# A change to a kernel

A Trainium2 kernel in raw Bass. Each change is traced through the code before it is run; then its result is given, and at the end why.

## The inputs

From the reference program:

~~~python
kernel_name = 'mk_macaron_d2_jaxref_r8_16f5ef'
~~~

The reference program's inputs, by name, type and shape:

~~~text
L0_attn_x: float32 [2, 2048, 128]
L0_attn_ln_w: float32 [128]
L0_attn_ln_b: float32 [128]
L0_attn_in_proj_w: float32 [772, 128]
L0_attn_conv_w: float32 [512, 4]
L0_attn_conv_b: float32 [512]
L0_attn_dt_bias: float32 [4]
L0_attn_A_log: float32 [4]
L0_attn_D: float32 [4]
L0_attn_norm_w: float32 [256]
L0_attn_out_proj_w: float32 [128, 256]
L0_ffn_weight: float32 [128, 128]
L0_ffn_gate_w: float32 [8, 128]
L0_ffn_lora_U: float32 [8, 16, 128]
L0_ffn_lora_V: float32 [8, 128, 16]
L1_attn_Wq: float32 [128, 128]
L1_attn_bq: float32 [128]
L1_attn_Wk: float32 [128, 128]
L1_attn_bk: float32 [128]
L1_attn_Wv: float32 [128, 128]
L1_attn_bv: float32 [128]
L1_attn_Wp: float32 [128, 128]
L1_attn_bp: float32 [128]
L1_ffn_gate_w: float32 [8, 128]
L1_ffn_experts_gate_up: float32 [8, 352, 128]
L1_ffn_experts_down: float32 [8, 128, 176]
L1_ffn_shared_gate_w: float32 [352, 128]
L1_ffn_shared_up_w: float32 [352, 128]
L1_ffn_shared_down_w: float32 [128, 352]
L1_ffn_shared_expert_gate_w: float32 [1, 128]
~~~

## The kernel

This version passes the check below. Parts that the changes do not touch are left out, as marked.

~~~python
from contextlib import ExitStack
from itertools import accumulate
import numpy as np
import concourse.bass as bass
import concourse.mybir as mybir
from concourse.alu_op_type import AluOpType as ALU
ACT = mybir.ActivationFunctionType
F32 = mybir.dt.float32
BF16 = mybir.dt.bfloat16
U32 = mybir.dt.uint32
I32 = mybir.dt.int32
AX = mybir.AxisListType
P = 128
BATCH, SEQ, DM = 2, 2048, 128
TILES_PER_BLOCK = 4
T4 = range(TILES_PER_BLOCK)
BT = TILES_PER_BLOCK * P
NBLK = BATCH * SEQ // BT
BLK_PER_BATCH = SEQ // BT
E0, RANK = 8, 16
UG = E0 * RANK + E0
HEADS, HDIM, DSTATE, DCONV = 4, 64, 128, 4
DINNER = HEADS * HDIM
XBC_CHUNKS = (DINNER + 2 * DSTATE) // P
CH_B, CH_C = DINNER // P, DINNER // P + 1
HALO = DCONV - 1
CHUNKS = 3
PRES, KEPT = 2, 6
FOLDED = [(2, 3), (2, 3)]
TAPPED = [tuple(c for c in range(XBC_CHUNKS) if c not in folded) for folded in FOLDED]
# ... lines 31 to 34 left out
SCH = 3
SCW = -(-ISHARED // (2 * SCH)) * 2
GATES = E1 + 1
ROUNDS = 2
SIZES = (4, 4, 4, 2, 2)
GROUPS = range(len(SIZES))
START = [0, *accumulate(SIZES)]
GROUP_OF = [g for g in GROUPS for _ in range(SIZES[g])]
NT = [n * TILES_PER_BLOCK for n in SIZES]
MAXT = [(TOPK * n * P + E1 * (P - 1)) // P for n in NT]
PAIRS = [-(-n // 2) for n in MAXT]
PAIR0 = [0, *accumulate(PAIRS)]
PAIR_OF = [(g, t) for g in GROUPS for t in range(PAIRS[g])]
MOST_NT, MOST_T = max(NT), max(MAXT)
SXS = 6
FOURS0 = [0, *accumulate(TOPK * n for n in SIZES)]
SENT = DM + 2
EMPTY_ROWS = 15
SPARE = EMPTY_ROWS * P + 2
EMPTY_LOADS = [-(-n // EMPTY_ROWS) for n in MAXT]
AHEADS, ADIM = 16, 8
QKV = 3 * DM
VW = QKV + 1
ND = DM + AHEADS
FFN0_W = (P, DM, UG, DM)
PROJ_W = (XBC_CHUNKS * P, DINNER + HEADS, XBC_CHUNKS * DCONV, XBC_CHUNKS, 1, 1)
SCAN_W = (HEADS, HEADS, HEADS, DINNER // P, DINNER // P * DM, P, P)
GATES_W = (E1, GATES, E1 * E1, MOST_NT, MOST_T, TOPK * MOST_NT, EMPTY_ROWS, SCH * SCW, SCH * SCW, SCH * DM)
ATTN_W = (AHEADS, QKV, QKV, DM, DM)
EPS = 1e-5
ATANH = [2.0 / (2 * k + 1) for k in range(8)]
FIRST = [-6.0, 20.1, 58.2, 69.3, 100.4, 125.5, 150.6, 175.7]
MAMBA = [16.3, 41.4, 66.5, 91.6, 116.7, 141.8, 166.9, 192.0]
CHUNK_AT = [29.3, 29.3, 29.3, 29.3, 29.3, 29.3, 29.3, 29.3]
GAP = 4.9
TAP_STEP = -4.07
FOLD_AT = 35.0
FINISH_AT = [12.7, 12.7, 12.7, 12.7, 12.7, 12.7, 12.7, 12.7]
AGAIN = [3.26, 3.26, 3.26, 3.26, -3.7, 3.26, 3.26, 3.26]
GATED_AT = [25.2, 25.2, 25.2, 25.2, 25.2, 25.2, 25.2, 25.2]
SORTED_AT = [7.0, 7.0, 7.0, 7.0, 7.0]
PAIR_AT = [23.9, 23.9, 23.9, 23.9, 23.9]
PACE = 3.27
COMBINED_AT = [19.3, 19.3, 4.3, 4.3, 4.3]
KV_AT = [104.8, 147.8, 197.8, 141.8, 147.8, 135.8, 147.8, 150.8]
SECOND_AT = [176.0, 209.0, 208.0, 281.0, 431.0, 426.0, 545.0, 515.0]
GATED_AGAIN_AT = [37.0, 37.0, 37.0, 37.0, 47.0, 47.0, 47.0, 47.0]
TAPPED_BY = [sum(len(TAPPED[k // BLK_PER_BATCH]) for k in range(b)) for b in range(NBLK + 1)]
FOLDED_BY = [XBC_CHUNKS * b - n for b, n in enumerate(TAPPED_BY)]
CHUNK = [[t + at + GAP * j for j in T4] for t, at in zip(MAMBA, CHUNK_AT)]
FINISH = [t[3] + at for t, at in zip(CHUNK, FINISH_AT)]
FFN0 = sorted([(FIRST[b], 0, b) for b in range(NBLK)] + [(FINISH[b] + AGAIN[b], 1, b) for b in range(NBLK)])
SECOND = [175.7 + t for t in SECOND_AT]
GATED = [t + at for t, at in zip(FINISH + SECOND, GATED_AT + GATED_AGAIN_AT)]
SORTED = [GATED[START[g + 1] - 1] + SORTED_AT[g] for g in GROUPS]
SEND_AT = [150.0, 150.0, 150.0, 150.0, 150.0]
PAIR = [[SORTED[g] + PAIR_AT[g] + PACE * k for k in range(PAIRS[g])] for g in GROUPS]
COMBINED = [PAIR[g][-1] + COMBINED_AT[g] + 10.0 * (i - START[g]) for i, g in enumerate(GROUP_OF)]
KV = [COMBINED[b] + KV_AT[b] for b in range(4)] + [max(COMBINED[b] + KV_AT[b], SECOND[b - 4] + 16.0) for b in range(4, NBLK)]
FFN0_AT = {(again, b): i for i, (_, again, b) in enumerate(FFN0)}
SEMAPHORES = """
# ... lines 96 to 102 stand in the diff
sx0 sx1 sx2 sx3 sx4 sx5 e_tr e_xT e_gu e_silu e_h e_trh e_hT e_down e_y sent0 sent1 sent2 sent3 added c_add store
k_var k_rstd k_shift k_xn k_turn k_xT k_qkv k_bias k_sub k_exp k_k k_q k_ctx k_ctxsum k_cm
o_turn o_qT o_bias o_num o_div o_addq o_turn2 o_oT o_proj o_res
dve pool place
""".split()
WINDOW, COOLS, WARMS = 3.413, 0.57, 0.9
FILLED = 0.8
FILLER = 0.222
LATENCY, PE_LATENCY, TRANSFER, TABLE = 0.12, 0.25, 2.2, 1.3
ROWS, UNDER_WAY = 1.6, 4
LOADED = 200.0
class Signals:
    def __init__(self, sems):
        self.sems, self.times, self.step, self.began, self.now = sems, {n: [] for n in sems}, {}, 0.0, 0.0
        self.late, self.since, self.filled = LATENCY, 0.0, 0
    def up(self, name, by=1, late=None):
        self.step[name] = by
        self.times[name].append(self.now + (late or (self.late if by == 1 else TRANSFER)))
        return self.sems[name], by
    def when(self, name, value):
        if value < 1:
            return 0.0
        times, nth = self.times[name], -(-value // self.step.get(name, 1))
        return times[nth - 1] if nth <= len(times) else None
class Clock:
    def __init__(self):
        self.window, self.busy, self.speed = 0, 0.0, 0.5
# ... lines 130 to 145 left out
        self.engine, self.signals, self.seen = engine, signals, {}
    def wait_ge(self, name, value):
        if value > self.seen.get(name, 0):
            self.seen[name] = value
            assert self.signals.when(name, value) is not None or name == "const", (name, value)
            self.engine.wait_ge(self.signals.sems[name], value)
class Bank:
    def __init__(self, tile):
        self.tile, self.freed = tile, ("const", 0)
class Two:
    def __init__(self, tile, banks):
        self.tile, self.banks = tile, banks
    def frees(self, name, value):
        for bank in self.banks:
# ... lines 160 to 162 left out
        self.psum, self.signals, self.held = psum, signals, {}
        self.banks = [Bank(psum[:, n, :]) for n in range(8)]
    def free(self, n, begin=0.0):
        freed = [self.signals.when(*k.freed) for k in self.banks]
# ... lines 167 to 175 left out
    def tile(self, *key):
        return self.held[key].tile
# ... lines 178 to 180 left out
        before = {}
# ... lines 182 to 211 left out
        self.piece, self.before, self.done = piece, before, -1
# ... lines 213 to 221 left out
        self.banks = [(1 if name == "bank" else 2, n) for name, n in needs if name in ("bank", "two")]
# ... lines 223 to 241 left out
def build(nc, d, out):
    with ExitStack() as ctx:
        def sb(name, shape, dt=F32):
            return ctx.enter_context(nc.sbuf_tensor(name, shape, dt))
        def ring(name, shape, n=2, dt=F32):
            return [sb(f"{name}{i}", shape, dt) for i in range(n)]
        def turned(tiles):
            return [t[:, :, :].rearrange("p j c -> p (j c)") for t in tiles]
        S = Signals({name: ctx.enter_context(nc.semaphore(name)) for name in SEMAPHORES})
# ... lines 251 to 260 left out
        ident, w0, ug0, v0 = views(w_ffn0, *FFN0_W)
# ... lines 262 to 265 left out
        dt_bias, a_log, d_skip, norm_w, out_w, tri_incl, tri_strict = views(w_scan, *SCAN_W)
        out_w = rows_of(out_w, DINNER // P)
        w_gates = sb("w_gates", [P, sum(GATES_W)])
        first_key, gate1, below, tile_start, slot_tile, place, spare, sg_w, su_w, sd_w = views(w_gates, *GATES_W)
        below, sd_w, place = rows_of(below, E1), rows_of(sd_w, SCH), rows_of(place, TOPK)
        w_attn = sb("w_attn", [P, sum(ATTN_W)])
        head_mask, qkv_w, qkv_b, p_w, p_b = views(w_attn, *ATTN_W)
        a_exp = sb("a_exp", [P, HEADS])
        gu_w = sb("gu_w", [P, E1 * 2 * IEXP])
        d_w = sb("d_w", [IHALF, E1 * 2 * DM])
        banks = Banks(ctx.enter_context(nc.psum_tensor("psum", [P, 8, 512], F32)), S)
        LNW = 4 * 6 + 4 * 2 + 4 + 4 + 4
        f0_ln = ring("f0_ln", [P, LNW])
        f0_xn = ring("f0_xn", [P, 4, DM])
        f0_xT = turned(f0_xn)
        f0_ex = ring("f0_ex", [P, 2, 2, E0])
        f0_gg = ring("f0_gg", [P, 2, 2, E0])
        f0_mx = ring("f0_mx", [P, 3, 2, 2])
        f0_tg = ring("f0_tg", [P, 4, DM])
        f0_tT = turned(f0_tg)
        m_ln = ring("m_ln", [P, LNW + 4 + 4 + 4 + 4])
        m_xh = ring("m_xh", [P, HALO + BT])
        m_xb = [t[:, HALO:].rearrange("p (j c) -> p j c", j=4) for t in m_xh]
        m_xT = [t[:, HALO:] for t in m_xh]
        m_halo = ring("m_halo", [P, XBC_CHUNKS, HALO])
        m_pre = ring("m_pre", [P, HALO + BT], PRES)
        m_cv = ring("m_cv", [P, XBC_CHUNKS, BT])
        m_g = ring("m_g", [P, 4, DINNER])
# ... lines 294 to 302 stand in the diff
        m_gT = [t[:, :, :].rearrange("p j c -> p (j c)").rearrange("p (c t) -> p c t", t=BT) for t in m_g]
        state = ring("state", [P, DINNER])
        state_q = sb("state_q", [P, DINNER])
        g_ln = ring("g_ln", [P, LNW])
        g_xn = ring("g_xn", [P, 4, SENT], KEPT)
        g_xT = ring("g_xT", [P, BT])
        g_g = ring("g_g", [P, 4, 4 * E1 + 4])
        g_s = ring("g_s", [P, 8, 4])
        s_sg = ring("s_sg", [P, SCH, BT])
        r_chosen = ring("r_chosen", [P, TOPK, MOST_NT * E1])
        r_score = ring("r_score", [P, MOST_NT])
        r_any = ring("r_any", [P, (MOST_NT + 1) * E1], dt=BF16)
        r_slot = ring("r_slot", [P, TOPK, MOST_NT], dt=U32)
        r_expert = ring("r_expert", [P, MOST_T], dt=I32)
        r_before = sb("r_before", [P, 2, (MOST_NT + 1) * E1], BF16)
        r_rank = sb("r_rank", [P, MOST_NT * E1])
        r_e = sb("r_e", [P, 4, E1])
        r_ee = sb("r_ee", [P, max(MOST_NT, E1, MOST_T) * E1])
        r_st = sb("r_st", [P, 3, max(TOPK * MOST_NT, MOST_T)])
        e_sx = ring("e_sx", [P, 2, SENT], SXS)
        e_xT = [t[:, :, 0:DM] for t in e_sx]
        e_h = ring("e_h", [P, 2 * 2 * P])
        e_hT = e_h
        e_y = ring("e_y", [P, 2, DM], 4)
        c_ys = sb("c_ys", [P, 2, TILES_PER_BLOCK, TOPK, DM])
        c_y = [c_ys[:, n, :, :, :] for n in range(2)]
        unused = c_ys[:, :, :, :, :].rearrange("p n j k c -> p (n j k c)")[:, 0:EMPTY_ROWS * SENT]
        k_ln = ring("k_ln", [P, LNW])
        k_xn = ring("k_xn", [P, 4, DM])
        k_xT = turned(k_xn)
        k_qkv = ring("k_qkv", [P, 4, VW])
        k_st = sb("k_st", [P, 3, 4 * 2 * AHEADS])
        a_q = ring("a_q", [P, 4, DM], BLK_PER_BATCH)
        a_ctx = ring("a_ctx", [P, DM + 1])
        a_cm = ring("a_cm", [P, DM + AHEADS])
        fold_w = {c: a_q[n] for n, c in enumerate(SCALED)}
        o_di = ring("o_di", [P, 2, 2, AHEADS])
# ... lines 340 to 344 left out
        carried = lambda k: k - -(-k // (SEQ // P))
# ... lines 346 to 348 left out
        def heads(ap, h=HEADS):
            return ap.rearrange("p (h c) -> p h c", h=h)
        def per_head(ap):
            return ap.unsqueeze(2).broadcast_to([P, HEADS, HDIM])
# ... lines 353 to 373 left out
        def kept(b):
            return list(enumerate(TAPPED[b // BLK_PER_BATCH], TAPPED_BY[b]))
        def left(b, n):
            return 0 if b % BLK_PER_BATCH == 0 else TAPPED_BY[b - 1] + n + 1
        def folded(b):
            return list(enumerate(FOLDED[b // BLK_PER_BATCH], FOLDED_BY[b]))
# ... lines 380 to 384 left out
        def tensor_program(e, on):
# ... lines 386 to 391 left out
            def transposes(bank, src, n=4, rows=P):
                for j in range(n):
                    last = e.transpose(bank.tile[0:rows, j * P:(j + 1) * P], src(j), ident[:, :])
# ... lines 395 to 436 left out
            def mamba(b):
                T, s, first = MAMBA[b], b % 2, b % BLK_PER_BATCH == 0
                xT, cv, dtt = m_xT[s], m_cv[s], m_dt[s]
                dt3 = dtt[:, :, :].rearrange("p k (j h) -> p k j h", h=HEADS)
# ... lines 441 to 447 left out
                for j in T4:
                    yield T + 9.5 + j * 0.6, 0.43, ("bank", 1), ("m_z", 4 * b + j), ("w_proj", 16), ("m_xT", b + 1), ("m_out", b - 1), ("m_gated", 4 * b - 4)
# ... lines 450 to 454 left out
                    e.matmul(bank.tile[:, 0:DINNER + HEADS], xT[:, j * P:(j + 1) * P], zdt_w[:, :],
                             start=True, stop=True).then_inc(*S.up("m_z"))
                    bank.freed = ("m_dtraw", 4 * b + j + 1)
                for n, (k, c) in enumerate(kept(b)):
                    yield T + 12.0 + TAP_STEP * n, 0.86, ("bank", 1), ("m_xbc", k), ("m_Y", 4 * b - 4), ("m_conv", k + 1 - PRES)
                    bank = banks.take(("m_xbc", k))
                    on.wait_ge(*bank.freed)
                    e.matmul(bank.tile[:, :], xbc_w[:, c * P:(c + 1) * P], xT[:, :],
                             start=True, stop=True).then_inc(*S.up("m_xbc"))
                    bank.freed = ("m_tap", k + 1)
                for n, (k, c) in enumerate(folded(b)):
                    yield T + FOLD_AT + 3.6 * n, 3.43, ("bank", 1), ("w_fold", len(SCALED)), ("m_fold", k), ("m_cvf", k - 1)
                    bank = banks.take(("m_fold", k))
                    on.wait_ge(*bank.freed)
                    keep_busy(bank)
                    on.wait_ge("w_fold", len(SCALED))
                    for tap in range(DCONV):
                        last = e.matmul(bank.tile[:, :], fold_w[c][:, tap, :], m_xh[s][:, tap:tap + BT],
                                        start=(tap == 0), stop=(tap == DCONV - 1))
                    last.then_inc(*S.up("m_fold"))
                    bank.freed = ("m_cvf", k + 1)
                yield T + 20.0, 0.66, ("bank", 1), ("m_y", 4 * b - 4), ("w_scan", 16), ("const", 3), ("m_dta", b + 1)
                bank = banks.take(("m_sums", b))
                on.wait_ge(*bank.freed)
                keep_busy(bank)
                on.wait_ge("w_scan", 16)
                on.wait_ge("const", 3)
                on.wait_ge("m_dta", b + 1)
                n = 4 * HEADS
                e.matmul(bank.tile[:, 0:n], tri_incl[:, :], dtt[:, 9, :], start=True, stop=True)
                e.matmul(bank.tile[:, n:2 * n], tri_strict[:, :], dtt[:, 9, :], start=True, stop=True)
                e.matmul(bank.tile[:, 2 * n:3 * n], ones[:, :], dtt[:, 9, :],
                         start=True, stop=True).then_inc(*S.up("m_sums"))
                bank.freed = ("m_exps", b + 1)
                yield None
            def chunk(b, j):
                s, first = b % 2, b % BLK_PER_BATCH == 0
                cv = m_cv[s]
# ... lines 493 to 500 stand in the diff
                on.wait_ge("m_cv", TAPPED_BY[b + 1] - (CH_C in TAPPED[b // BLK_PER_BATCH]))
                on.wait_ge("m_cvf", FOLDED_BY[b + 1] - (CH_C in FOLDED[b // BLK_PER_BATCH]))
                transposes(bank, lambda c: cv[:, c, tok], 3).then_inc(*S.up("m_tr"))
                bank.freed = ("m_xt", k + 1)
                bank = banks.take(("m_G", k))
                on.wait_ge(*bank.freed)
                on.wait_ge("m_cv", TAPPED_BY[b + 1])
                on.wait_ge("m_cvf", FOLDED_BY[b + 1])
                e.matmul(bank.tile[:, 0:P], cv[:, CH_B, tok], cv[:, CH_C, tok],
                         start=True, stop=True).then_inc(*S.up("m_G"))
# ... lines 511 to 520 stand in the diff
                keep_busy(bank)
                on.wait_ge("m_xds", k + 1)
                e.matmul(bank.tile[:, 0:DINNER], ch[:, 2 * P:3 * P], ch[:, 6 * P:8 * P],
                         start=True, stop=True).then_inc(*S.up("m_S"))
                bank.freed = ("m_state", k + 1)
                yield (t + 4.5, 1.26, ("bank", 1), ("m_M", k + 1), ("m_xdt", k + 1),
                       ("m_state", 0 if first and j == 0 else k))
                bank = banks.take(("m_Y", k))
                on.wait_ge(*bank.freed)
                keep_busy(bank)
                if not (first and j == 0):
                    on.wait_ge("m_state", k)
                    e.matmul(bank.tile[:, DINNER:2 * DINNER], cv[:, CH_C, tok], state[(k + 1) % 2][:, :],
                             start=True, stop=True)
                on.wait_ge("m_M", k + 1)
                on.wait_ge("m_xdt", k + 1)
                for h in range(HEADS):
                    c = slice(h * HDIM, (h + 1) * HDIM)
                    last = e.matmul(bank.tile[:, c], m_et[k % 2][:, h, :],
                                    ch[:, 4 * P + h * HDIM:4 * P + (h + 1) * HDIM], start=True, stop=True)
                last.then_inc(*S.up("m_Y"))
                bank.freed = ("m_y", k + 1)
                yield None
            def finish(b):
                T, s = FINISH[b], b % 2
                for c in range(DINNER // P):
                    yield T + 0.5 * c, 0.43, ("bank", 1), ("m_gturn", 2 * b + c), ("m_gated", 4 * b + 4)
                    bank = banks.take(("m_gT", 2 * b + c))
                    on.wait_ge(*bank.freed)
                    keep_busy(bank)
                    on.wait_ge("m_gated", 4 * b + 4)
# ... lines 552 to 708 left out
            def attn_out(b):
# ... lines 710 to 717 left out
                bank.freed = ("o_qT", b + 1)
                yield T + 1.5, 0.96, ("two", 1), ("o_proj", b), ("o_qT", b + 1), ("k_cm", b // BLK_PER_BATCH + 1)
# ... lines 720 to 723 left out
                on.wait_ge("o_qT", b + 1)
                on.wait_ge("k_cm", b // BLK_PER_BATCH + 1)
                for j in T4:
                    last = e.matmul(two.banks[j // 2].tile[:, (j % 2) * ND:(j % 2 + 1) * ND], o_qT[:, j * P:(j + 1) * P],
# ... lines 728 to 736 left out
                bank.freed = ("o_oT", b + 1)
                yield T + 9.0, 0.88, ("bank", 1), ("o_oT", b + 1)
# ... lines 739 to 741 left out
                on.wait_ge("o_oT", b + 1)
                for j in T4:
                    last = e.matmul(bank.tile[:, j * P:(j + 1) * P], o_oT[:, j * P:(j + 1) * P], p_w[:, :],
# ... lines 745 to 753 left out
        def vector_program(e, on):
# ... lines 755 to 777 left out
            def ffn0(i):
# ... lines 779 to 794 left out
                wide = lambda ap: ap.unsqueeze(3).broadcast_to([P, 2, 2, E0])
# ... lines 796 to 808 left out
                for k in range(2):
                    last = e.tensor_tensor(f0_tg[s][:, 2 * k:2 * k + 2, :].rearrange("p j (e r) -> p j e r", r=RANK),
                                           ug[:, k, :, 0:E0 * RANK].rearrange("p j (e r) -> p j e r", r=RANK),
                                           gg[:, k, :, :].unsqueeze(3).broadcast_to([P, 2, E0, RANK]), ALU.mult)
# ... lines 813 to 818 left out
            def mamba(b):
                T, s, first, x = MAMBA[b], b % 2, b % BLK_PER_BATCH == 0, blk(b)
                dtt, cv, g, ex = m_dt[s], m_cv[s], m_g[s], m_ex[s]
                dt3 = dtt[:, :, :].rearrange("p k (j h) -> p k j h", h=HEADS)
                row = lambda k: dtt[:, k, :]
# ... lines 824 to 832 left out
                e.scalar_tensor_tensor(shifted, mv[:, :, 0].unsqueeze(1).broadcast_to([P, 2, 4]), -1.0, rstd, ALU.mult, ALU.mult)
                e.tensor_scalar(grown, rstd[:, 0, :], 1.0, None, ALU.add).then_inc(*S.up("m_shift"))
                for j in T4:
                    yield T + 11.0 + 0.6 * j, 0.16, ("m_dtraw", 4 * b + j), ("m_silu_z", 4 * b + j + 1), ("m_gated", 4 * b - 4), ("w_scan", 16)
                    on.wait_ge("w_scan", 16)
                    on.wait_ge("m_gated", 4 * b - 4)
                    on.wait_ge("m_silu_z", 4 * b + j + 1)
                    e.tensor_tensor(dt3[:, 0, j, :], banks.tile("m_z", 4 * b + j)[:, DINNER:DINNER + HEADS], dt_bias[:, :],
# ... lines 841 to 848 left out
                own(e.reciprocal(row(4), row(3)))
                settled()
                own(e.scalar_tensor_tensor(row(5), row(2), ATANH[7], row(4), ALU.mult, ALU.mult))
                settled()
                own(e.scalar_tensor_tensor(row(6), row(5), 1.0 / ATANH[7] ** 2, row(5), ALU.mult, ALU.mult))
                settled()
                own(e.scalar_tensor_tensor(row(7), row(6), ATANH[6] / ATANH[7], row(6), ALU.add, ALU.mult))
                settled()
                for k in (5, 4, 3, 2, 1):
                    own(e.scalar_tensor_tensor(row(7), row(7), ATANH[k] / ATANH[7], row(6), ALU.add, ALU.mult))
                    settled()
                own(e.scalar_tensor_tensor(row(7), row(7), ATANH[0] / ATANH[7], row(5), ALU.add, ALU.mult))
                settled()
                own(e.scalar_tensor_tensor(row(8), row(0), 0.0, row(7), ALU.max, ALU.add))
                settled()
                on.wait_ge("a_exp", 1)
                e.scalar_tensor_tensor(dt3[:, 9, :, :], dt3[:, 8, :, :], -1.0, a_exp[:, :].unsqueeze(1).broadcast_to([P, 4, HEADS]),
                                       ALU.mult, ALU.mult).then_inc(*S.up("m_dta"))
                for n, (k, c) in enumerate(kept(b)):
                    yield T + 15.0 + TAP_STEP * n, 2.5, ("m_conv", k), ("m_tap", k + 1), ("m_halo_in", k + 1)
                    pre = m_pre[k % PRES]
                    on.wait_ge("m_tap", k + 1)
                    on.wait_ge("m_halo_in", k + 1)
                    for tap in range(HALO):
                        v = e.scalar_tensor_tensor(cv[:, c, :], pre[:, tap:tap + BT], conv_w[:, c, tap:tap + 1], cv[:, c, :],
                                                   ALU.mult, ALU.add)
                        if tap < HALO - 1:
# ... lines 876 to 881 stand in the diff
                yield None
            def chunk(b, j):
                first, ex = b % BLK_PER_BATCH == 0, m_ex[b % 2]
                t, k = CHUNK[b][j], 4 * b + j
                hj = slice(j * HEADS, (j + 1) * HEADS)
                ch, et = m_ch[k % CHUNKS], m_et[k % 2]
                xt, gm, x_d = ch[:, 0:3 * P], ch[:, 3 * P:4 * P], ch[:, 8 * P:10 * P]
                old, new = state[(k + 1) % 2], state[k % 2]
                yield t + 1.0, 0.28, ("m_G", k + 1)
                on.wait_ge("m_G", k + 1)
                e.tensor_tensor(gm, banks.tile("m_G", k)[:, 0:P], tri_incl[:, :], ALU.mult).then_inc(*S.up("m_gm"))
                yield t + 2.5, 0.82, ("m_decay", k + 1), ("m_gm", k + 1)
                on.wait_ge("m_decay", k + 1)
                on.wait_ge("m_gm", k + 1)
                e.tensor_tensor(et[:, :, :], et[:, :, :], gm.unsqueeze(1).broadcast_to([P, HEADS, P]),
                                ALU.mult).then_inc(*S.up("m_M"))
                yield t + 5.0, 0.42, ("m_S", k + 1), ("m_Y", k), ("m_stateq", carried(k + 1))
                on.wait_ge("m_S", k + 1)
                on.wait_ge("m_Y", k)
                if first and j == 0:
                    on.wait_ge("m_stateq", carried(k))
                    e.tensor_copy(new[:, :], banks.tile("m_S", k)[:, 0:DINNER]).then_inc(*S.up("m_state"))
                else:
                    on.wait_ge("m_stateq", carried(k + 1))
                    e.tensor_tensor(new[:, :], state_q[:, :], banks.tile("m_S", k)[:, 0:DINNER],
                                    ALU.add).then_inc(*S.up("m_state"))
                yield t + 6.0, 1.27, ("m_Y", k + 1), ("m_dx", k + 1)
                ybank = banks.tile("m_Y", k)
                on.wait_ge("m_Y", k + 1)
                on.wait_ge("m_dx", k + 1)
                v = e.tensor_tensor(x_d, ybank[:, 0:DINNER], x_d, ALU.add)
                if not (first and j == 0):
                    own(v)
                    own(e.tensor_tensor(heads(xt[:, 0:DINNER]), heads(ybank[:, DINNER:2 * DINNER]),
                                        per_head(ex[:, 0, hj]), ALU.mult))
                    settled()
                    v = e.tensor_tensor(x_d, x_d, xt[:, 0:DINNER], ALU.add)
                v.then_inc(*S.up("m_y"))
                yield None
            def finish(b):
                T, s, x = FINISH[b], b % 2, blk(b)
                yield T + 5.0, 1.15, ("m_out", b + 1), ("m_rrms", b + 1), ("m_sum", b + 1)
                on.wait_ge("m_out", b + 1)
                on.wait_ge("m_rrms", b + 1)
                on.wait_ge("m_sum", b + 1)
                for j in T4:
# ... lines 928 to 931 left out
            def gates(i):
# ... lines 933 to 952 left out
                wide = lambda ap: ap.unsqueeze(2).broadcast_to([P, 4, E1])
                keys = first_key[:, :].unsqueeze(1).broadcast_to([P, 4, E1])
# ... lines 955 to 969 left out
                own(e.scalar_tensor_tensor(rest, chosen[0], -3.0e38, below, ALU.mult, ALU.add))
# ... lines 971 to 1008 left out
            def sort(g):
# ... lines 1010 to 1012 left out
                last_of = lambda ap, n: ap.unsqueeze(2).broadcast_to([P, ap.shape[1], n])
                among = lambda ap, n: ap.unsqueeze(1).broadcast_to([P, n, ap.shape[1]])
# ... lines 1015 to 1097 left out
            def attn_kv(b):
# ... lines 1099 to 1119 left out
                wide = lambda ap: ap.unsqueeze(3).broadcast_to([P, 4, ap.shape[2], ADIM])
# ... lines 1121 to 1125 left out
                yield (T + 14.0, 3.6, ("k_exp", b + 1), ("o_addq", b - BLK_PER_BATCH + 1),
                       ("o_turn", b - BLK_PER_BATCH + 1), ("m_fold", FOLDED_BY[NBLK]))
# ... lines 1128 to 1136 left out
                on.wait_ge("m_fold", FOLDED_BY[NBLK])
# ... lines 1138 to 1147 left out
                if nth == BLK_PER_BATCH - 1:
                    on.wait_ge("k_ctxsum", b + 1)
                    own(e.tensor_tensor(cm[:, 0:DM].rearrange("p (h c) -> p h c", c=ADIM),
                                        ctx_t[:, 0:DM].rearrange("p (h c) -> p h c", c=ADIM),
                                        head_mask[:, :].unsqueeze(2).broadcast_to([P, AHEADS, ADIM]), ALU.mult))
# ... lines 1153 to 1155 left out
            def attn_out(b):
# ... lines 1157 to 1164 left out
                on.wait_ge("m_Y", 4 * NBLK)
                for k in range(2):
                    last = e.tensor_tensor(o[:, 2 * k:2 * k + 2, :].rearrange("p j (h c) -> p j h c", c=ADIM),
                                           nd[:, k, :, 0:DM].rearrange("p j (h c) -> p j h c", c=ADIM),
                                           di[:, k, :, :].unsqueeze(3).broadcast_to([P, 2, AHEADS, ADIM]), ALU.mult)
# ... lines 1170 to 1183 left out
        def scalar_program(e, on):
            def normalise(dst, src, t, done):
                _, _, _, rstd, shifted = ln_parts(t)
                for j in T4:
                    last = e.activation(dst[:, j, :], src[:, j, :], ACT.Identity, scale=rstd[:, j:j + 1],
                                        bias=shifted[:, j:j + 1])
# ... lines 1190 to 1192 left out
            def ffn0(i):
# ... lines 1194 to 1202 left out
                yield T + 7.2, 0.23, "exp", ("f0_sub", i + 1)
                on.wait_ge("f0_sub", i + 1)
                ex = f0_ex[s][:, :, :, :]
                e.activation(ex, ex, ACT.Exp).then_inc(*S.up("f0_exp"))
# ... lines 1207 to 1210 left out
            def mamba(b):
                T, s, x = MAMBA[b], b % 2, blk(b)
                dtt, cv, g, ex = m_dt[s], m_cv[s], m_g[s], m_ex[s]
                _, _, rstd, shifted, _ = m_ln_parts(m_ln[s])
                yield T + 3.0, 1.65, ("m_shift", b + 1), ("m_xbc", TAPPED_BY[max(b - 1, 0)]), ("m_fold", FOLDED_BY[max(b - 1, 0)])
                on.wait_ge("m_shift", b + 1)
                on.wait_ge("m_xbc", TAPPED_BY[max(b - 1, 0)])
                on.wait_ge("m_fold", FOLDED_BY[max(b - 1, 0)])
                for j in T4:
                    last = e.activation(m_xb[s][:, j, :], x[:, j, :], ACT.Identity, scale=rstd[:, 1, j:j + 1],
                                        bias=shifted[:, 1, j:j + 1])
                last.then_inc(*S.up("m_xn"))
                yield (T + 8.7, 1.0, ("w_proj", 16), ("m_turn", b + 1), ("m_out", b - 1), ("const", 3), ("m_fold", FOLDED_BY[b]))
                on.wait_ge("w_proj", 16)
                on.wait_ge("m_turn", b + 1)
                on.wait_ge("m_fold", FOLDED_BY[b])
                if FOLDED[b // BLK_PER_BATCH] and b % BLK_PER_BATCH == 0:
                    on.wait_ge("const", 3)
                    e.activation(m_xh[s][:, 0:HALO], ones[:, 0:HALO], ACT.Copy, scale=0.0)
                if FOLDED[b // BLK_PER_BATCH] and b % BLK_PER_BATCH < BLK_PER_BATCH - 1:
                    e.activation(m_xh[1 - s][:, 0:HALO], banks.tile("m_x", b)[:, BT - HALO:], ACT.Identity, scale=ln_w[:, 0:1],
                                 bias=ln_b[:, 0:1])
                e.activation(m_xT[s][:, :], banks.tile("m_x", b)[:, :], ACT.Identity, scale=ln_w[:, 0:1],
                             bias=ln_b[:, 0:1]).then_inc(*S.up("m_xT"))
                for j in T4:
                    yield T + 10.2 + 0.6 * j, 0.38, "silu", ("m_silu_z", 4 * b + j), ("m_z", 4 * b + j + 1), ("m_out", b - 1)
                    on.wait_ge("m_out", b - 1)
                    on.wait_ge("m_z", 4 * b + j + 1)
                    e.activation(g[:, j, :], banks.tile("m_z", 4 * b + j)[:, 0:DINNER], ACT.Silu).then_inc(*S.up("m_silu_z"))
                for n, (k, c) in enumerate(kept(b)):
                    pre = m_pre[k % PRES]
                    yield (T + 12.5 + TAP_STEP * n, 1.3, ("m_tap", k), ("m_xbc", k + 1), ("m_conv", k + 1 - PRES), ("m_halo_out", k + 1 - PRES),
                           ("m_Y", 4 * b - 4))
                    bank = banks.tile("m_xbc", k)
                    on.wait_ge("m_xbc", k + 1)
                    on.wait_ge("m_conv", k + 1 - PRES)
                    on.wait_ge("m_halo_out", k + 1 - PRES)
                    e.activation(pre[:, HALO:HALO + BT], bank[:, :], ACT.Copy)
# ... lines 1249 to 1256 stand in the diff
                             ACT.Exp).then_inc(*S.up("m_exps"))
                yield None
            def residual(b):
                x = blk(b)
                _, _, _, shifted, grown = m_ln_parts(m_ln[b % 2])
                yield MAMBA[b] + 25.0, 1.65, ("m_xn", b + 1)
                on.wait_ge("m_xn", b + 1)
                for j in T4:
                    last = e.activation(x[:, j, :], x[:, j, :], ACT.Identity, scale=grown[:, j:j + 1],
                                        bias=shifted[:, 0, j:j + 1])
                last.then_inc(*S.up("m_sum"))
                yield None
            def softplus(b):
                dtt = m_dt[b % 2]
                yield MAMBA[b] + 13.6, 0.21, "exp", ("m_neg", b + 1)
                on.wait_ge("m_neg", b + 1)
                e.activation(dtt[:, 2, :], dtt[:, 1, :], ACT.Exp).then_inc(*S.up("m_spexp"))
                yield None
            def folds(b, k, c):
                cv = m_cv[b % 2]
                yield MAMBA[b] + 17.0, 0.7, "silu", ("m_fold", k + 1), ("m_Y", 4 * b - 4)
                on.wait_ge("m_fold", k + 1)
                on.wait_ge("m_Y", 4 * b - 4)
                e.activation(cv[:, c, :], banks.tile("m_fold", k)[:, :], ACT.Silu, bias=conv_b[:, c:c + 1]).then_inc(*S.up("m_cvf"))
                yield None
            def conv(b, n, k, c):
                cv = m_cv[b % 2]
                yield MAMBA[b] + (17.5 + TAP_STEP * n if n < 3 else 23.0), 0.63, "silu", ("m_conv", k + 1)
                on.wait_ge("m_conv", k + 1)
                e.activation(cv[:, c, :], cv[:, c, :], ACT.Silu).then_inc(*S.up("m_cv"))
                yield None
# ... lines 1288 to 1300 stand in the diff
                on.wait_ge("m_res", b - 1)
                on.wait_ge("m_sq", k)
                e.activation(m_sq[:, :], g[:, j, :], ACT.Square, accum_out=m_rs[s][:, 0, j:j + 1]).then_inc(*S.up("m_sq"))
                yield None
            def finish(b):
                T, s = FINISH[b], b % 2
                for c in range(DINNER // P):
                    k = 2 * b + c
                    yield T + 0.8 + 0.5 * c, 0.69, ("m_gT", k), ("m_gturn", 2 * b + 2), ("m_sq", 4 * b + 4)
                    on.wait_ge("m_gturn", 2 * b + 2)
                    on.wait_ge("m_sq", 4 * b + 4)
                    e.activation(m_gT[s][:, c, :], banks.tile("m_gT", k)[:, :], ACT.Copy,
                                 scale=norm_w[:, c:c + 1]).then_inc(*S.up("m_gT"))
                yield None
            def gates(i):
                T, s, b = GATED[i], i % 2, i % NBLK
                yield T + 3.0, 1.65, ("g_shift", i + 1), *given_out(i)
                for signal in given_out(i):
                    on.wait_ge(*signal)
                on.wait_ge("g_shift", i + 1)
                normalise(g_xn[i % KEPT][:, :, 0:DM], blk(b), g_ln[s], "g_xn")
                yield T + 4.7, 0.6, ("g_turn", i + 1), ("s_up", SCH * (i - 1))
                on.wait_ge("g_turn", i + 1)
                on.wait_ge("s_up", SCH * (i - 1))
                copy(g_xT[s][:, :], banks.tile("g_x", i)[:, :], "g_xT")
                yield T + 7.2, 0.29, "exp", ("g_sub", i + 1), ("s_res", i - 1)
                logits = banks.tile("g_logits", i)[:, 0:4 * GATES].rearrange("p (j e) -> p j e", e=GATES)
                on.wait_ge("g_sub", i + 1)
                on.wait_ge("s_res", i - 1)
                e.activation(g_s[s][:, 6, :], logits[:, :, E1], ACT.Exp, scale=-1.0).then_inc(*S.up("g_sgexp"))
                e.activation(g_g[s][:, 0, :], g_g[s][:, 0, :], ACT.Exp).then_inc(*S.up("g_exp"))
# ... lines 1332 to 1338 left out
            def experts(g, t):
# ... lines 1340 to 1355 left out
                for j in range(m):
                    last = e.activation(e_y[k % 4][:, j, :], banks.tile("e_y", k)[:, j * P:(j + 1) * P], ACT.Copy,
                                        scale=e_sx[k % SXS][:, j, DM + 1:DM + 2])
                last.then_inc(*S.up("e_y"))
                yield None
            def attn_kv(b):
# ... lines 1362 to 1369 left out
                yield T + 13.0, 1.06, "exp", ("k_sub", b + 1)
                qk = k_qkv[s][:, :, 0:2 * DM]
                on.wait_ge("k_sub", b + 1)
                e.activation(qk, qk, ACT.Exp).then_inc(*S.up("k_exp"))
                yield None
            def attn_out(b):
# ... lines 1376 to 1379 left out
                on.wait_ge("m_Y", 4 * NBLK)
                copy(o_qT[:, :], banks.tile("o_q", b)[:, :], "o_qT")
                yield T + 8.2, 0.6, ("o_turn2", b + 1)
                on.wait_ge("o_turn2", b + 1)
                copy(o_oT[:, :], banks.tile("o_o", b)[:, :], "o_oT")
                yield None
            def decays():
                yield MAMBA[0] + 3.5, 0.1, "exp", ("w_scan", 16)
                on.wait_ge("w_scan", 16)
                e.activation(a_exp[:, :], a_log[:, :], ACT.Exp).then_inc(*S.up("a_exp"))
# ... lines 1390 to 1400 left out
        def gpsimd_program(e, on):
# ... lines 1402 to 1410 left out
            def mamba(b):
                T, s, first, x = MAMBA[b], b % 2, b % BLK_PER_BATCH == 0, blk(b)
                dtt, ex, g, rs = m_dt[s], m_ex[s], m_g[s], m_rs[s]
                _, veps, rstd, _, _ = m_ln_parts(m_ln[s])
                yield T + 2.0, 1.64, ("m_var", b + 1)
                on.wait_ge("m_var", b + 1)
                on.wait_ge("const", 1)
                e.tensor_tensor(rstd, veps, neghalf[:, :].unsqueeze(1).broadcast_to([P, 2, 4]), ALU.pow).then_inc(*S.up("m_rstd"))
                for n, (k, c) in enumerate(kept(b)):
                    pre = m_pre[k % PRES]
                    yield T + 11.5 + TAP_STEP * n, 0.19, ("m_halo_in", k), ("m_conv", k + 1 - PRES), ("m_halo_out", k + 1 - PRES), ("m_halo_out", left(b, n))
                    on.wait_ge("m_conv", k + 1 - PRES)
                    on.wait_ge("m_halo_out", k + 1 - PRES)
                    on.wait_ge("m_halo_out", left(b, n))
                    if first:
                        e.memset(pre[:, 0:HALO], 0.0).then_inc(*S.up("m_halo_in"))
                    else:
                        e.tensor_copy(pre[:, 0:HALO], m_halo[(b + 1) % 2][:, c, :]).then_inc(*S.up("m_halo_in"))
                yield None
            def halo(b, n, k, c):
                yield MAMBA[b] + 14.5 + TAP_STEP * n, 0.19, ("m_tap", k + 1), ("m_halo_in", k + 1)
                on.wait_ge("m_tap", k + 1)
                on.wait_ge("m_halo_in", k + 1)
                e.tensor_copy(m_halo[b % 2][:, c, :], m_pre[k % PRES][:, BT:BT + HALO]).then_inc(*S.up("m_halo_out"))
                yield None
            def chunk(b, j):
                first = b % BLK_PER_BATCH == 0
                dtt, ex, g = m_dt[b % 2], m_ex[b % 2], m_g[b % 2]
                t, k = CHUNK[b][j], 4 * b + j
                hj = slice(j * HEADS, (j + 1) * HEADS)
# ... lines 1441 to 1451 stand in the diff
                e.tensor_tensor(heads(x_dt), xh, per_head(dtt[:, 8, hj]), ALU.mult).then_inc(*S.up("m_xdt"))
                on.wait_ge("m_dtr", b + 1)
                e.tensor_tensor(heads(x_dtr), xh, per_head(dtt[:, 10, hj]), ALU.mult).then_inc(*S.up("m_xds"))
                e.tensor_tensor(heads(x_d), xh, per_head(d_skip[:, :]), ALU.mult).then_inc(*S.up("m_dx"))
                if not (first and j == 0):
                    yield t + 4.2, 0.57, ("m_state", k), ("m_exps", b + 1)
                    on.wait_ge("m_state", k)
                    on.wait_ge("m_exps", b + 1)
                    e.tensor_tensor(heads(state_q[:, :]), heads(state[(k + 1) % 2][:, :]), per_head(ex[:, 2, hj]),
                                    ALU.mult).then_inc(*S.up("m_stateq"))
                yield t + 9.0, 0.69, ("m_y", k + 1), ("m_silu_z", k + 1)
                on.wait_ge("m_y", k + 1)
                on.wait_ge("m_silu_z", k + 1)
                e.tensor_tensor(g[:, j, :], ch[:, 8 * P:10 * P], g[:, j, :], ALU.mult).then_inc(*S.up("m_gated"))
                yield None
            def finish(b):
                T, rs = FINISH[b], m_rs[b % 2]
                yield T + 0.5, 1.29, ("m_sq", 4 * b + 4), ("m_res", b - 1)
                on.wait_ge("m_sq", 4 * b + 4)
                on.wait_ge("m_res", b - 1)
                e.tensor_scalar(rs[:, 1, :], rs[:, 0, :], 1.0 / DINNER, EPS, ALU.mult, ALU.add).then_inc(*S.up("pool"))
                on.wait_ge("pool", b + 1)
                e.tensor_tensor(rs[:, 2, :], rs[:, 1, :], neghalf[:, :], ALU.pow).then_inc(*S.up("m_rrms"))
                yield None
            def gates(i):
                yield GATED[i] + 2.0, 1.02, ("g_var", i + 1)
                on.wait_ge("g_var", i + 1)
# ... lines 1479 to 1524 left out
            def attn_out(b):
# ... lines 1526 to 1529 left out
                e.tensor_tensor(x, x, p_b[:, :].unsqueeze(1).broadcast_to([P, 4, DM]), ALU.add).then_inc(*S.up("o_bias"))
# ... lines 1531 to 1549 left out
            def tri_cast():
                yield MAMBA[0] + 1.0, 0.55, ("w_scan", 16)
                on.wait_ge("w_scan", 16)
                e.tensor_copy(tri_b[:, :], tri_incl[:, :]).then_inc(*S.up("const"))
                yield None
            def taps():
                for c in SCALED:
                    yield MAMBA[0] + 2.0, 1.15, ("w_proj", 16), ("w_taps", 16 * len(SCALED))
                    on.wait_ge("w_proj", 16)
                    on.wait_ge("w_taps", 16 * len(SCALED))
                    e.tensor_tensor(fold_w[c][:, :, :], fold_w[c][:, :, :],
                                    xbc_w[:, c * P:(c + 1) * P].unsqueeze(1).broadcast_to([P, DCONV, P]),
                                    ALU.mult).then_inc(*S.up("w_fold"))
# ... lines 1563 to 1569 left out
        def sync_program(e, on):
# ... lines 1571 to 1583 left out
            for n, c in enumerate(SCALED):
                issued(256)
                e.dma_start(fold_w[c][:, :, :], d["taps"][:, n, :, :]).then_inc(*S.up("w_taps", 16))
# ... lines 1587 to 1644 left out
def every_row(a):
    return np.broadcast_to(np.asarray(a, np.float32).reshape(1, -1), (P, np.size(a)))
# ... lines 1647 to 1699 left out
~~~

## The check

Each version is built for the chip and then run in the instruction-level simulator with its race detector on. The run must end, and the outputs must be finite and agree with the reference within bounds. A version can fail by a data race, a semaphore race, a deadlock, NaN or inf, wrong values, a read of memory that it has not written, or a refusal by the build. The simulator fills memory that was never written with NaN and refuses most reads of bytes that still belong to an earlier tile.

## Change 1, to the kernel above

~~~diff
--- before.py
+++ after.py
@@ -96,7 +96,7 @@
 in0 in1 in2 in3 x4 w_ffn0 w_proj w_scan w_gates w_late const a_exp
 f0_var f0_rstd f0_shift f0_xn f0_turn f0_xT f0_ug f0_sub f0_exp f0_tg f0_tgT f0_tT f0_out f0_res
 m_var m_rstd m_shift m_xn m_sum m_turn m_xT m_z m_silu_z m_dtraw m_neg m_spexp m_dta m_sums m_exps m_dtr
-w_taps w_fold m_fold m_cvf m_xbc m_tap m_halo_in m_halo_out m_conv m_cv m_seg m_tr m_G m_xt m_gm m_D m_decay m_xdt m_xds m_dx m_M m_S m_Y
+w_taps w_fold m_fold m_cvf m_xbc m_tap m_halo_in m_halo_out m_conv m_cv m_run m_apart m_tr m_G m_xt m_gm m_D m_decay m_xdt m_xds m_dx m_M m_S m_Y
 m_state m_stateq m_y m_gated m_sq m_rrms m_gturn m_gT m_out m_res
 g_var g_rstd g_shift g_xn g_turn g_xT g_logits g_sub g_sgexp g_exp g_any g_weight g_score s_gate s_up s_silu s_h s_down s_res
 r_before r_rank r_free r_slot r_expert empty zeros scatter0 scatter1
@@ -294,9 +294,9 @@
         m_dt = ring("m_dt", [P, 11, 4 * HEADS])
         m_ex = ring("m_ex", [P, 3, 4 * HEADS])
         m_rs = ring("m_rs", [P, 3, 4])
-        m_seg = ring("m_seg", [P, HEADS, P])
-        m_et = m_seg
-        o_qT, o_oT = (t[:, :, :].rearrange("p h t -> p (h t)") for t in m_seg)
+        m_et = ring("m_et", [P, HEADS, P])
+        m_run = ring("m_run", [P, 4 * HEADS])
+        o_qT, o_oT = (t[:, :, :].rearrange("p h t -> p (h t)") for t in m_et)
         o_o = o_oT.rearrange("p (j c) -> p j c", c=DM)
         m_ch = ring("m_ch", [P, 10 * P], CHUNKS)
         m_sq = sb("m_sq", [P, DINNER])
@@ -493,8 +493,8 @@
                 t, k = CHUNK[b][j], 4 * b + j
                 tok = slice(j * P, (j + 1) * P)
                 ch = m_ch[k % CHUNKS]
-                yield (t, 1.4, ("bank", 3), ("m_gated", k + 1 - CHUNKS), ("m_cv", TAPPED_BY[b + 1]), ("m_cvf", FOLDED_BY[b + 1]),
-                       ("m_seg", k + 1))
+                yield (t, 0.98, ("bank", 3), ("m_gated", k + 1 - CHUNKS), ("m_cv", TAPPED_BY[b + 1]), ("m_cvf", FOLDED_BY[b + 1]),
+                       ("m_run", b + 1))
                 bank = banks.take(("m_tr", k))
                 on.wait_ge(*bank.freed)
                 keep_busy(bank)
@@ -511,10 +511,11 @@
                 bank.freed = ("m_gm", k + 1)
                 bank = banks.take(("m_D", k))
                 on.wait_ge(*bank.freed)
-                on.wait_ge("m_seg", k + 1)
-                e.matmul(bank.tile[:, :], tri_strict[:, :], m_seg[k % 2][:, :, :].rearrange("p h t -> p (h t)"),
-                         start=True, stop=True).then_inc(*S.up("m_D"))
-                bank.freed = ("m_decay", k + 1)
+                on.wait_ge("m_run", b + 1)
+                for h in range(HEADS):
+                    last = e.transpose(bank.tile[:, h * P:(h + 1) * P], m_run[s][:, j * HEADS + h:j * HEADS + h + 1].broadcast_to([P, P]), ident[:, :])
+                last.then_inc(*S.up("m_D"))
+                bank.freed = ("m_apart", k + 1)
                 yield t + 4.0, 0.43, ("bank", 1), ("m_xds", k + 1)
                 bank = banks.take(("m_S", k))
                 on.wait_ge(*bank.freed)
@@ -876,6 +877,10 @@
                             own(v)
                             settled()
                     v.then_inc(*S.up("m_conv"))
+                yield T + 22.9, 0.2, ("m_sums", b + 1), ("m_Y", 4 * b - 4)
+                on.wait_ge("m_sums", b + 1)
+                on.wait_ge("m_Y", 4 * b - 4)
+                e.tensor_scalar(m_run[s][:, :], banks.tile("m_sums", b)[:, 0:4 * HEADS], 1.0, None, ALU.mult).then_inc(*S.up("m_run"))
                 yield T + 23.6, 0.23, ("m_exps", b + 1)
                 on.wait_ge("m_exps", b + 1)
                 e.tensor_tensor(row(10), row(8), ex[:, 1, :], ALU.mult).then_inc(*S.up("m_dtr"))
@@ -1249,8 +1254,8 @@
                     on.wait_ge("m_Y", 4 * b - 4)
                     e.activation(cv[:, c, :], bank[:, :], ACT.Identity, scale=conv_w[:, c, HALO:HALO + 1],
                                  bias=conv_b[:, c:c + 1]).then_inc(*S.up("m_tap"))
-                yield T + 23.2, 0.21, "exp", ("m_sums", b + 1), ("m_y", 4 * b - 4), ("m_stateq", carried(4 * b - 4))
-                on.wait_ge("m_sums", b + 1)
+                yield T + 23.2, 0.21, "exp", ("m_run", b + 1), ("m_y", 4 * b - 4), ("m_stateq", carried(4 * b - 4))
+                on.wait_ge("m_run", b + 1)
                 on.wait_ge("m_y", 4 * b - 4)
                 on.wait_ge("m_stateq", carried(4 * b - 4))
                 e.activation(ex[:, :, :], banks.tile("m_sums", b)[:, 0:12 * HEADS].rearrange("p (k n) -> p k n", k=3),
@@ -1288,13 +1293,18 @@
             def chunk(b, j):
                 s, g = b % 2, m_g[b % 2]
                 t, k = CHUNK[b][j], 4 * b + j
-                yield t + 1.0, 1.1, "exp", ("m_tr", k + 1), ("m_gated", k + 1 - CHUNKS), ("m_D", k + 1)
+                yield t + 1.0, 2.0, "exp", ("m_tr", k + 1), ("m_gated", k + 1 - CHUNKS), ("m_D", k + 1), ("m_Y", k - 1)
                 on.wait_ge("m_tr", k + 1)
                 on.wait_ge("m_gated", k + 1 - CHUNKS)
                 copy(m_ch[k % CHUNKS][:, 0:3 * P], banks.tile("m_tr", k)[:, 0:3 * P], "m_xt")
                 on.wait_ge("m_D", k + 1)
-                e.activation(m_et[k % 2][:, :, :], banks.tile("m_D", k)[:, :].rearrange("p (h t) -> p h t", h=HEADS),
-                             ACT.Exp).then_inc(*S.up("m_decay"))
+                on.wait_ge("m_Y", k - 1)
+                for h in range(HEADS):
+                    last = e.activation(m_et[k % 2][:, h, :], banks.tile("m_D", k)[:, h * P:(h + 1) * P], ACT.Relu, scale=-1.0,
+                                        bias=m_run[s][:, j * HEADS + h:j * HEADS + h + 1])
+                last.then_inc(*S.up("m_apart"))
+                on.wait_ge("m_apart", k + 1)
+                e.activation(m_et[k % 2][:, :, :], m_et[k % 2][:, :, :], ACT.Exp, scale=-1.0).then_inc(*S.up("m_decay"))
                 yield t + 10.0, 0.4, ("m_gated", k + 1), ("m_rrms", b - 1), ("m_res", b - 1), ("m_sq", k)
                 on.wait_ge("m_gated", k + 1)
                 on.wait_ge("m_rrms", b - 1)
@@ -1441,11 +1451,6 @@
                 ch = m_ch[k % CHUNKS]
                 xh = heads(ch[:, 0:DINNER])
                 x_dt, x_dtr, x_d = (ch[:, (4 + 2 * n) * P:(6 + 2 * n) * P] for n in range(3))
-                yield t - 1.2, 1.0, ("m_dta", b + 1), ("m_Y", k - 1)
-                on.wait_ge("m_dta", b + 1)
-                on.wait_ge("m_Y", k - 1)
-                e.tensor_tensor(m_seg[k % 2][:, :, :], tri_incl[:, :].unsqueeze(1).broadcast_to([P, HEADS, P]),
-                                dtt[:, 9, hj].unsqueeze(2).broadcast_to([P, HEADS, P]), ALU.mult).then_inc(*S.up("m_seg"))
                 yield t + 1.5, 1.73, ("m_xt", k + 1), ("m_gated", k + 1 - CHUNKS), ("m_dtr", b + 1)
                 on.wait_ge("m_xt", k + 1)
                 on.wait_ge("m_gated", k + 1 - CHUNKS)
~~~

### Trace

1. The hunks, in order.
- Semaphores: `m_seg` goes, `m_run` and `m_apart` come.
- SBUF: `m_et` becomes its own ring [P, 4, 128]; new ring `m_run` [P, 16] fp32; `o_qT`, `o_oT` alias `m_et`.
- Tensor `chunk` yield: needs `("m_run", b + 1)` in place of `("m_seg", k + 1)`.
- Tensor `chunk`: bank `m_D` is filled by four transposes of a broadcast column of `m_run[s]`; it is freed by `m_apart`.
- Vector `mamba`: a new `tensor_scalar` copies columns 0:16 of bank `m_sums` to `m_run[s]`.
- Scalar `mamba`: the Exp of `m_sums` waits on `m_run` in place of `m_sums`.
- Scalar `chunk`: four Relu activations from `m_D` into `m_et[k % 2]`, a wait on `m_apart`, then an Exp in place.
- GpSimd `chunk`: the `m_seg` product and its two waits go.

2. Values. Let a be `dtt[:, 9, :]`, which is -dt·exp(a_log), never positive. From `ex[:, 0]` scaling the carried output, `tri_incl` as lhsT gives the inclusive sum cs[t], so `tri_incl[p, t]` is 1 for p ≤ t; `tri_strict` gives the remainder, 1 for p > s. The old D[s, h, t] was the sum of a over s < p ≤ t: cs[t] - cs[s] for t > s, else 0.
New: column j·4+h of `m_run` holds cs for tile j, head h, matching `hj` and the "(j h)" layout. Broadcast, in[p, c] = cs[p]; transposed, out[c, p] = cs[p], so partition s, column t holds cs[t]. Relu(-cs[t] + cs[s]) is cs[s] - cs[t] for t > s and 0 for t ≤ s. Exp with scale -1 gives exp(cs[t] - cs[s]) or 1. This equals the old decay, never exceeds 1, and differs only by fp32 rounding of a difference of sums.

3. Do Vector and Scalar meet on bank `m_sums`? The Trainium skill's "PSUM — Partial Sum Buffer" warns that two engines on one bank collide even when both only read. Vector reads after `on.wait_ge("m_sums", b + 1)` and increments `m_run`; Scalar's Exp now has `on.wait_ge("m_run", b + 1)`. For b = 0: `m_sums` 1, `m_run` 1, `m_exps` 1; for b = 7 all three reach 8. The reads are serial, and `bank.freed = ("m_exps", b + 1)` follows both.

4. Writes of `m_run[s]` against readers two blocks back. Block b writes slot b % 2, read in block b-2 by the transposes and as Relu bias for k = 4b-8 … 4b-5. The write waits `("m_Y", 4 * b - 4)`, which is the Y matmuls of k = 4b-5. For b = 2 the value 4 is Y of k = 3, which waited on `m_M` 4, after `m_decay` 4, after `m_apart` 4, after `m_D` 4. For b = 7 the value 24 is k = 23, last chunk of block 5. For b = 0 and 1 the values -4 and 0 are skipped and the slot is fresh. Earlier chunks are covered by the counts of the same chain, provided the chunks of each engine are emitted in order of k; `CHUNK` times rise with k: block 0 ends at 16.3+29.3+14.7 = 60.3, block 1 starts at 70.7.

5. First reads of `m_run`. Tensor has `on.wait_ge("m_run", b + 1)` before the transposes, and all 16 columns on 128 partitions are written by then. Scalar reads the bias after `on.wait_ge("m_D", k + 1)`, itself after Tensor's wait, so the write is complete.

6. Bank `m_D`. Four transposes fill columns 0:128 … 384:512, the whole bank, nothing accumulating. `m_D` rises on the last; matmuls complete in program order by "TensorE: Matmul & The Clock Gate". Scalar's Relus are the only readers, and `m_apart` on the last frees the bank; the Scalar queue is strict FIFO. Each chunk increments `m_D`, `m_apart`, `m_decay` once, 32 in all.

7. `m_et[k % 2]`. The earlier readers of the slot on other engines are Vector's `m_M` product and the Y matmuls of k-2. `on.wait_ge("m_Y", k - 1)` is the count of Y for k-2: k = 2 waits 1 (Y of 0), k = 17 waits 16 (Y of 15), k = 31 waits 30. That wait moved over from the removed GpSimd block. The Relus write disjoint heads. The Exp reads what they wrote on the same engine, and `on.wait_ge("m_apart", k + 1)` stands between. Vector still waits `m_decay`. Attention's use of the alias stays behind `("m_Y", 4 * NBLK)`.

8. Waits lost with the GpSimd block: `m_dta` b+1 and `m_Y` k-1. GpSimd's first remaining read is `dtt[:, 8, hj]`, before `on.wait_ge("m_dtr", b + 1)`, behind `m_xt` k+1 only. Is row 8 written by then? Vector writes row 8, settles, then increments `m_dta`. For j ≥ 1: `m_xt` k+1 comes from Scalar after its earlier wait on `m_D` k, after `m_run` b+1, `m_sums`, `m_dta` b+1; covered. For j = 0 the copy precedes the `m_D` wait, so another chain is needed. `m_xt` follows `m_tr`, which follows `m_cv` at `TAPPED_BY[b + 1]` less (3 in (0, 1)) = 0, so 2b+2. `m_cv` follows `m_conv`, incremented by Vector in the `kept` loop that stands after the `m_dta` instruction in the same generator, row 8 already settled. So `m_conv` carries row 8 to GpSimd. Scalar's own wait `m_run` b+1 in `mamba`, at T+23.2 before the chunk at T+30.3, gives a second path.
`m_Y` k-1 for `ch`: slot k % 3 is guarded by `m_gated` k-2, which follows `m_y`, `m_Y` and, through `m_state`, the S matmul of k-3 issued before Y on Tensor. Enough.

9. Deadlock? Vector's new piece needs `m_sums` b+1 (Tensor, needing `m_dta` b+1, earlier in Vector's generator) and Y of block b-2. Scalar's chunk k needs Y of k-2, whose inputs `m_decay` k-1 come earlier on Scalar. All new waits appear in the yields except `m_apart`, raised within the piece just before its wait, so the `when` assertion holds. The ordering code is left out.

10. Legality. `tensor_scalar` has one PSUM input and an fp32 SBUF output. Relu with an immediate scale and a [P, 1] SBUF bias has the form of an ACTIVATE, and "ScalarE: Activation LUTs" lists relu in the exp set. The transpose input has partition step one row and a free step of 0, count 128, fp32 into fp32 PSUM. Whether a zero step is accepted on a TensorE operand, the Trainium skill does not say; this stays open. One semaphore net is added; SBUF grows by 2 × 64 bytes of data per partition, and the total cannot be formed.

11. Weighing. No race, stale read or wrong value shows in the printed lines. The riskiest new accesses are GpSimd's read of row 8, closed by the `m_cv` wait before `m_tr`, and the overwrite of `m_run[s]`, closed by `on.wait_ge("m_Y", 4 * b - 4)`. The open risk is a build refusal of the broadcast transpose operand, with a reshuffled schedule a smaller one. The forecast is a pass.

Verdict before the run: it passes the check (chance of passing: 66 in 100).

### Result

The version passed the check.

## Why change 1 passed

A near version failed with a data race:

~~~text
PsumBankConflict: PSUM bank conflict (core 0): Activation READ(psum) and the earlier DVE READ(psum) both use PSUM bank 2, partitions 0-31, and nothing orders them: the earlier instruction is DVE instruction #120 and engine Activation is only synchronized with DVE instructions through #119.
Prior Instruction I-623 : DVE TensorScalarPtr wait:S[m_sums]>=1 out=[dt.float32@m_run0_set:[[16, 128], [1, 16]]] in=[dt.float32@psum_set+1024:[[4096, 128], [1, 16]], -1] op0=AluOpType.mult reverse0=False op1=AluOpType.bypass reverse1=False apply_transpose=False is_tensor_scalar_addr=False is_scalar_tensor_tensor=False is_tensor_tensor_scan=False negate_second_output=False  update:S[m_run]++1
[cut]
~~~

From that version to this one (the hunks that bear on the fault; 6 others are left out):

~~~diff
--- before.py
+++ after.py
@@ -487,5 +486,5 @@
                 e.matmul(bank.tile[:, 2 * n:3 * n], ones[:, :], dtt[:, 9, :],
                          start=True, stop=True).then_inc(*S.up("m_sums"))
-                bank.freed = ("m_dtr", b + 1)
+                bank.freed = ("m_exps", b + 1)
                 yield None
             def chunk(b, j):
@@ -882,5 +881,5 @@
                 on.wait_ge("m_sums", b + 1)
                 on.wait_ge("m_Y", 4 * b - 4)
-                e.tensor_scalar(m_run[s][:, :], banks.tile("m_sums", b)[:, 0:4 * HEADS], -1.0, None, ALU.mult).then_inc(*S.up("m_run"))
+                e.tensor_scalar(m_run[s][:, :], banks.tile("m_sums", b)[:, 0:4 * HEADS], 1.0, None, ALU.mult).then_inc(*S.up("m_run"))
                 yield T + 23.6, 0.23, ("m_exps", b + 1)
                 on.wait_ge("m_exps", b + 1)
@@ -1256,6 +1255,6 @@
                     e.activation(cv[:, c, :], bank[:, :], ACT.Identity, scale=conv_w[:, c, HALO:HALO + 1],
                                  bias=conv_b[:, c:c + 1]).then_inc(*S.up("m_tap"))
-                yield T + 23.2, 0.21, "exp", ("m_sums", b + 1), ("m_y", 4 * b - 4), ("m_stateq", carried(4 * b - 4))
-                on.wait_ge("m_sums", b + 1)
+                yield T + 23.2, 0.21, "exp", ("m_run", b + 1), ("m_y", 4 * b - 4), ("m_stateq", carried(4 * b - 4))
+                on.wait_ge("m_run", b + 1)
                 on.wait_ge("m_y", 4 * b - 4)
                 on.wait_ge("m_stateq", carried(4 * b - 4))
~~~

The change gives PSUM bank `m_sums` a second reader: Vector's new `tensor_scalar` copies columns 0:16 into `m_run[s]`, while Scalar's Exp reads columns 0:48. In the kernel before the change Scalar was the bank's only printed reader, so `on.wait_ge("m_sums", b + 1)` sufficed there.

The deciding rule is in the Trainium skill's "PSUM — Partial Sum Buffer": two engines on one bank and quadrant at once collide, reads against reads included, and colliding readers mostly get wrong data. The message applies the same rule.

The line that keeps it right is Scalar's `on.wait_ge("m_run", b + 1)`. `m_run` rises when Vector's read completes, so the order is matmuls, Vector read, Scalar read, and `bank.freed = ("m_exps", b + 1)` follows both.

The near version kept Scalar on `m_sums`, so both readers were released by one increment with nothing between them. The message names I-623, the `TensorScalarPtr` waiting on `m_sums` >= 1 and writing `m_run0`, so block 0. The Activation instruction is cut from the message; it is likely the Exp into `ex`. The near version's `bank.freed = ("m_dtr", b + 1)` orders only the bank's next writer, not the two readers.

The transpose operand with a zero free step passed the build and the simulator; on a chip it is not run.

The trace in hindsight. Step 3 decided it: both readers of bank `m_sums` were named and closed with `on.wait_ge("m_run", b + 1)`, the wait the near version lacks. Step 8's words "behind `m_xt` k+1 only" overlook the printed `on.wait_ge("m_gated", k + 1 - CHUNKS)` before the same read; that wait only adds order and leaves the step's result standing.

Step 2 inferred the contents of `tri_incl` and `tri_strict` from their use, as their construction is left out; the agreement with the reference bears the algebra out. The emission order assumed in steps 4, 8 and 9 rested on left-out scheduling code. The result settles step 10's doubt about the zero-step transpose operand for the build and the simulator only, and it settles that the added space and semaphore fit.

To carry over. When a change adds a second engine reading a PSUM bank that already has a reader, check that one reader is ordered behind the other's read, as by a wait on its completion semaphore, not both released by the matmul's alone, and that the signal freeing the bank follows both reads.
